# A change to a kernel

A Trainium2 kernel in raw Bass. Each change is traced through the code before it is run; then its result is given, and at the end why.

## The inputs

From the reference program:

~~~python
kernel_name = 'mk_dlrm_tower_d1_rec_r8_09a21f'
~~~

The reference program's inputs, by name, type and shape:

~~~text
dense_ctx: float32 [1024, 16]
ids: int32 [1024, 32]
tbl_0: float32 [1000, 64]
tbl_1: float32 [1000, 64]
tbl_2: float32 [12500, 64]
tbl_3: float32 [1250, 64]
tbl_4: float32 [125000, 64]
tbl_5: float32 [125000, 64]
tbl_6: float32 [1000, 64]
tbl_7: float32 [1250, 64]
tbl_8: float32 [125000, 64]
tbl_9: float32 [1000, 64]
tbl_10: float32 [12500, 64]
tbl_11: float32 [12500, 64]
tbl_12: float32 [1000, 64]
tbl_13: float32 [1250, 64]
tbl_14: float32 [1250, 64]
tbl_15: float32 [1250, 64]
tbl_16: float32 [12500, 64]
tbl_17: float32 [12500, 64]
tbl_18: float32 [1250, 64]
tbl_19: float32 [1000, 64]
tbl_20: float32 [1250, 64]
tbl_21: float32 [12500, 64]
tbl_22: float32 [12500, 64]
tbl_23: float32 [1000, 64]
tbl_24: float32 [1250, 64]
tbl_25: float32 [1250, 64]
tbl_26: float32 [12500, 64]
tbl_27: float32 [1000, 64]
tbl_28: float32 [1000, 64]
tbl_29: float32 [1000, 64]
tbl_30: float32 [1000, 64]
tbl_31: float32 [1000, 64]
W_top1: float32 [512, 512]
b_top1: float32 [512]
W_top2: float32 [512, 256]
b_top2: float32 [256]
W_top3: float32 [256, 1]
L0_rec_W: float32 [496, 64, 64]
~~~

## The kernel

This version passes the check below.

~~~python
from contextlib import ExitStack
import numpy as np
import concourse.bass as bass
from concourse import mybir
ALU = mybir.AluOpType
ACT = mybir.ActivationFunctionType
F32 = mybir.dt.float32
F32R = mybir.dt.float32r
P = 128
B = 1024
F = 32
D = 64
FP = F // 2
HB = 512
HALVES = B // HB
BT = HB // P
NPAIR = F * (F - 1) // 2
NCTX = 16
STEPS = FP * HALVES
UNITS = 2 * NPAIR // 4 + FP // 2
CHUNK = 64
CHUNKS = UNITS // CHUNK
H1, H2 = 512, 256
MLP_BANKS = H1 // P + H2 // P + 1
RING = 3
REDUCE_LAG = 2
REDUCE_BATCH = 3
PRODS = REDUCE_LAG + REDUCE_BATCH
RAW = 2
WSLOTS = 4
GATHERS = 4
X_RING = 4
X_SLOTS = 20
RESIDENT = 6
PIECE = 8
SHARED = (13, 7)
FREE = (13, 9)
DVE_PIECES = 1
X_LATEST = 11
X_AHEAD = 6
X_APART = 4
LO_AFTER = (1, 3)
ROWS_AFTER = 2
ROWS_AT_ONCE = FP + 4
MLP_STEPS = (2, 3, 4)
def first_pair(i):
    return sum(F - 1 - a for a in range(i))
def step_of(g):
    return g // FP, FP - 1 - g % FP
def resident(g):
    return g % FP < RESIDENT
def fields_to_split(g):
    h, m = step_of(g)
    return [i for i in (2 * m + 1, 2 * m) if i < F - 1 and not (h and resident(g))]
def pool_splits(piece):
    g, i, a, n = piece
    h, s = divmod(g, FP)
    return s >= FREE[h] or (s >= SHARED[h] and a >= DVE_PIECES * PIECE)
def pieces_of_field(i):
    pairs = F - 1 - i
    return [(a, min(PIECE, pairs - a)) for a in range(0, pairs, PIECE)]
def groups_of_step(m):
    return [m] + list(range(FP - 1, m, -1))
def row_fields():
    rows = []
    for g in range(FP):
        m = step_of(g)[1]
        for k in groups_of_step(m):
            if k == m:
                rows.append((NPAIR + m, first_pair(2 * m)))
            else:
                for i in (2 * m, 2 * m + 1):
                    a = first_pair(i) + 2 * k - i - 1
                    rows.append((a, a + 1))
    return rows
def z_row(u):
    return 32 * (u % 4) + 2 * (u % CHUNK // 4)
def w1_rows():
    index = np.zeros((P, CHUNKS), np.int32)
    for u, (a, b) in enumerate(row_fields()):
        index[z_row(u), u // CHUNK] = a
        index[z_row(u) + 1, u // CHUNK] = b
    return index
def make_plan():
    groups, pieces, prepare = [], [], []
    units = 0
    for g in range(STEPS):
        for k in groups_of_step(step_of(g)[1]):
            groups.append((g, k, units))
            units += 1 if k == step_of(g)[1] else 2
        mine = []
        for i in fields_to_split(g):
            for a, n in pieces_of_field(i):
                mine.append(("split_w", len(pieces)))
                pieces.append((g, i, a, n))
        prepare.append((mine, [("transpose", g), ("split_x", (g, 0)), ("split_x", (g, 1))]))
    first = [next(G for G, x in enumerate(groups) if x[0] == g) for g in range(STEPS)] + [len(groups)]
    before = [[] for _ in groups]
    rows = [(odd, t) for odd in (0, 1) for t in range(BT)]
    for g in range(STEPS):
        w, x = prepare[g]
        if g == 0:
            before[0] += [("gather", (a, *row)) for a in range(GATHERS + 1) for row in rows] + w + x
            continue
        begin, end = first[g - 1], first[g]
        if g > FP // 2:
            end -= 2
        if g <= FP:
            rows_at = min(end, begin + 1)
            at = max(rows_at, end - X_LATEST)
        else:
            at = rows_at = min(end, max(first[g - X_RING + 1], end - X_AHEAD, at + X_APART))
        for n, piece in enumerate(w):
            before[begin + n * (end - begin) // len(w)].append(piece)
        before[at] += x[:1]
        if g + GATHERS < STEPS:
            for n, row in enumerate(rows):
                spot = rows_at + (ROWS_AFTER + n if g + GATHERS > ROWS_AT_ONCE else 0)
                before[spot].append(("gather", (g + GATHERS, *row)))
            if g + GATHERS == FP:
                before[rows_at].append(("gather_w1", 0))
        for late, split in zip(LO_AFTER, x[1:]):
            before[min(end, at + late)].append(split)
    plan, done, diagonal = [("context", h) for h in range(HALVES)], 0, -1
    def reduce_up_to(n):
        nonlocal done
        while done < n:
            plan.append(("reduce", done))
            done += 1
    for G, (g, k, u) in enumerate(groups):
        h, m = step_of(g)
        if k == m:
            reduce_up_to(diagonal + 1)
            diagonal = G
            if h and g % FP in MLP_STEPS:
                reduce_up_to(first[FP])
                n = MLP_STEPS.index(g % FP) + 1
                plan += [("layer1_early", 0)] * (n == 1) + [(f"layer{n}", 0)]
        plan += before[G]
        plan.append(("project", G))
        if G + 1 - done >= REDUCE_LAG + REDUCE_BATCH:
            reduce_up_to(done + REDUCE_BATCH)
    plan.append(("layer1_early", HALVES - 1))
    reduce_up_to(len(groups))
    plan += [(f"layer{n}", HALVES - 1) for n in (1, 2, 3)]
    return plan, groups, pieces
def dlrm_tower(nc, dense_ctx, ids, tables, W, W1, b1, W2, b2, W3, w1_index, out):
    plan, groups, pieces = make_plan()
    last_of_chunk = {}
    for G, (g, k, u) in enumerate(groups):
        n = 1 if k == step_of(g)[1] else 2
        for x in range(u, u + n):
            if x % CHUNK == CHUNK - 1:
                last_of_chunk[G] = x // CHUNK
    ctx = ExitStack()
    with ctx:
        def sb(name, shape, dt=F32):
            return ctx.enter_context(nc.sbuf_tensor(name, shape, dt))
        def sem(name):
            return ctx.enter_context(nc.semaphore(name))
        ids_sb = sb("ids_sb", [P, HALVES * BT, F], mybir.dt.int32)
        w1_index_sb = sb("w1_index_sb", [P, CHUNKS], mybir.dt.int32)
        context_rows = sb("context_rows", [P, HALVES * BT, NCTX])
        gathered = sb("gathered", [P, GATHERS, BT, 2, D])
        raw_w = sb("raw_w", [D, RAW, F - 1, D])
        w_split = sb("w_split", [P, WSLOTS, F, D], F32R)
        w_resident = sb("w_resident", [P, 2 * RESIDENT ** 2, D], F32R)
        x_hi = sb("x_hi", [P, X_RING, 2, HB], F32R)
        x_lo = sb("x_lo", [P, X_RING, 2, HB], F32R)
        X = sb("X", [P, X_SLOTS, HB])
        products = sb("products", [P, PRODS, 2, HB])
        diagonal = sb("diagonal", [P, HALVES, HB])
        ident = sb("ident", [P, P])
        ones_window = sb("ones_window", [P, 62])
        diag_window = sb("diag_window", [P, FP, 62])
        z = sb("z", [P, CHUNKS, HB])
        h1 = sb("h1", [P, H1 // P, HB])
        h2 = sb("h2", [P, H2 // P, HB])
        w1_sb = sb("w1_sb", [P, CHUNKS, H1])
        w2_sb = sb("w2_sb", [P, H1 // P, H2])
        w3_sb = sb("w3_sb", [P, H2 // P])
        b1_sb = sb("b1_sb", [P, H1 // P])
        b2_sb = sb("b2_sb", [P, H2 // P])
        y = h1[0:1, 0, :]
        left = ctx.enter_context(nc.psum_tensor("left", [P, RING, 2, HB], F32))
        xT = ctx.enter_context(nc.psum_tensor("xT", [P, HB], F32))
        z_sum = ctx.enter_context(nc.psum_tensor("z_sum", [P, HB], F32))
        ids_loaded = sem("ids_loaded")
        index_loaded = sem("index_loaded")
        context_loaded = sem("context_loaded")
        w1_loaded = sem("w1_loaded")
        mlp_loaded = sem("mlp_loaded")
        raw_loaded = [sem(f"raw_loaded{r}") for r in range(RAW)]
        rows_gathered = [sem(f"rows_gathered{r}") for r in range(GATHERS)]
        constants_zeroed = sem("constants_zeroed")
        ident_ready = sem("ident_ready")
        windows_ready = sem("windows_ready")
        diagonal_zeroed = sem("diagonal_zeroed")
        split_zeroed = sem("split_zeroed")
        transposed = sem("transposed")
        context_placed = sem("context_placed")
        x_hi_natural = sem("x_hi_natural")
        x_copied = sem("x_copied")
        x_lo_natural = sem("x_lo_natural")
        x_hi_doubled = sem("x_hi_doubled")
        x_lo_doubled = sem("x_lo_doubled")
        w_hi_ready = sem("w_hi_ready")
        w_lo_by_dve = sem("w_lo_by_dve")
        w_lo_by_pool = sem("w_lo_by_pool")
        projected = sem("projected")
        multiplied = sem("multiplied")
        reduced = sem("reduced")
        z_copied = sem("z_copied")
        layer_summed = sem("layer_summed")
        layer_copied = sem("layer_copied")
        y_stored = sem("y_stored")
        slot, freed, use, mlp_banks = {}, [], 0, 0
        for what, n in plan:
            if what == "project":
                slot[what, n] = use
                freed.append((multiplied, n + 1))
                use += 1
            elif what in ("layer1_early", "layer2", "layer3"):
                for piece in range(2 if what == "layer1_early" else 1):
                    slot[what.removesuffix("_early"), n, piece] = use
                    mlp_banks += 1 if what == "layer3" else 2
                    freed.append((layer_copied, mlp_banks))
                    use += 1
        def claim(eng, n):
            if n >= RING:
                eng.wait_ge(*freed[n - RING])
            return n % RING
        def groups_through(g):
            return sum(1 for x in groups if x[0] <= g)
        diag_group = [next(G for G, x in enumerate(groups) if x[0] == g) for g in range(STEPS)]
        last_use = {}
        for G, (g, k, u) in enumerate(groups):
            last_use[step_of(g)[0], k] = G
        def units_through(G):
            g, k, u = groups[G]
            return u + (1 if k == step_of(g)[1] else 2)
        loads = [(g, i) for g in range(STEPS) for i in fields_to_split(g)]
        last_piece = {x[:2]: n for n, x in enumerate(pieces)}
        def weights(g, i, part, cell, n):
            s = g % FP
            if resident(g):
                at = 2 * (s * s + (s + 1) * (i % 2)) + cell
                return w_resident[part, at:at + n, :]
            return w_split[part, i % WSLOTS, cell:cell + n, :]
        def wait_w_lo(eng, n):
            by_pool = sum(pool_splits(x) for x in pieces[:n + 1])
            by_dve = n + 1 - by_pool
            if by_pool:
                eng.wait_ge(w_lo_by_pool, by_pool)
            if by_dve:
                eng.wait_ge(w_lo_by_dve, by_dve)
        def x_slot(h, k):
            return (FP * h + FP - 1 - k) % X_SLOTS
        block = ctx.enter_context(nc.Block())
        def split_w_lo(eng, n, made):
            g, i, a, pairs = pieces[n]
            load = loads.index((g, i))
            eng.wait_ge(w_hi_ready, n + 1)
            cell = a + 1 - i % 2
            eng.tensor_tensor(weights(g, i, slice(D, P), cell, pairs), raw_w[:, load % RAW, a:a + pairs, :],
                              weights(g, i, slice(0, D), cell, pairs).bitcast(F32), ALU.subtract).then_inc(made, 1)
        @block.sync
        def _(sp):
            sp.dma_start(ids_sb[:, :, :], ids.rearrange("(t p) f -> p t f", p=P)).then_inc(ids_loaded, 16)
            sp.dma_start(context_rows[:, :, :], dense_ctx.rearrange("(t p) f -> p t f", p=P)).then_inc(context_loaded, 16)
            sp.dma_start(w1_index_sb[:, :], w1_index).then_inc(index_loaded, 16)
            for n, (g, i) in enumerate(loads):
                if n >= RAW:
                    wait_w_lo(sp, last_piece[loads[n - RAW]])
                a, pairs = first_pair(i), F - 1 - i
                sp.dma_start(raw_w[:, n % RAW, 0:pairs, :],
                             W[a:a + pairs].rearrange("p d e -> d p e")).then_inc(raw_loaded[n % RAW], 16)
                if n == 6:
                    sp.dma_start(w2_sb[:, :, :], W2.rearrange("(c p) n -> p c n", p=P)).then_inc(mlp_loaded, 16)
                    with nc.allow_non_contiguous_dma(reason="a few hundred words"):
                        sp.dma_start(w3_sb[:, :], W3.rearrange("(c p) n -> p (c n)", p=P)).then_inc(mlp_loaded, 16)
                        sp.dma_start(b1_sb[:, :], b1.rearrange("(c p) -> p c", p=P)).then_inc(mlp_loaded, 16)
                        sp.dma_start(b2_sb[:, :], b2.rearrange("(c p) -> p c", p=P)).then_inc(mlp_loaded, 16)
            for h in range(HALVES):
                sp.wait_ge(layer_copied, MLP_BANKS * (h + 1))
                sp.dma_start(out[h * HB:(h + 1) * HB, :].rearrange("b o -> o b"), y).then_inc(y_stored, 16)
            sp.wait_ge(y_stored, 16 * HALVES)
        @block.gpsimd
        def _(pool):
            nc.gpsimd.memset(ident[:, :], 0.0).then_inc(constants_zeroed, 1)
            nc.gpsimd.memset(ones_window[:, :], 0.0).then_inc(constants_zeroed, 1)
            nc.gpsimd.memset(diag_window[:, :, :], 0.0).then_inc(constants_zeroed, 1)
            pool.wait_ge(constants_zeroed, 3)
            nc.gpsimd.affine_select(out=ident[:, :], in_=ident[:, :], compare_op=ALU.not_equal, fill=1.0, base=0,
                                    pattern=[[-1, P]], channel_multiplier=1).then_inc(ident_ready, 1)
            pool.wait_ge(ids_loaded, 16)
            def gather(g, odd, t):
                h, m = step_of(g)
                f = 2 * m + odd
                if g >= GATHERS and (odd, t) == (0, 0):
                    pool.wait_ge(transposed, HALVES + g - GATHERS + 1)
                pool.indirect_dma_start(
                    out=gathered[:, g % GATHERS, t, odd, :], out_offset=None, in_=tables[f],
                    in_offset=bass.IndirectOffsetOnAxis(ap=ids_sb[:, h * BT + t, f:f + 1], axis=0),
                ).then_inc(rows_gathered[g % GATHERS], 16)
            def gather_w1():
                pool.wait_ge(index_loaded, 16)
                for c in range(CHUNKS):
                    pool.indirect_dma_start(
                        out=w1_sb[:, c, :], out_offset=None, in_=W1,
                        in_offset=bass.IndirectOffsetOnAxis(ap=w1_index_sb[:, c:c + 1], axis=0),
                    ).then_inc(w1_loaded, 16)
            for what, n in plan:
                if what == "gather":
                    gather(*n)
                elif what == "gather_w1":
                    gather_w1()
                elif what == "split_w" and pool_splits(pieces[n]):
                    split_w_lo(pool, n, w_lo_by_pool)
        @block.vector
        def _(dve):
            nc.vector.memset(diagonal[:, :, :], 0.0).then_inc(diagonal_zeroed, 1)
            nc.vector.memset(w_split[:, 0:WSLOTS:2, 0, :].bitcast(F32), 0.0).then_inc(split_zeroed, 1)
            for g in range(RESIDENT):
                zeros = weights(g, 2 * step_of(g)[1], slice(0, P), 0, 1)
                nc.vector.memset(zeros.bitcast(F32), 0.0).then_inc(split_zeroed, 1)
            dve.wait_ge(constants_zeroed, 3)
            nc.vector.memset(ones_window[0:D, 30:31], 1.0).then_inc(windows_ready, 1)
            nc.vector.memset(ones_window[D:P, 31:32], 1.0).then_inc(windows_ready, 1)
            nc.vector.memset(diag_window[D:P, :, 31:32], 1.0).then_inc(windows_ready, 1)
            dve.wait_ge(ident_ready, 1)
            nc.vector.tensor_copy(diag_window[0:NCTX, :, 30], ident[0:NCTX, 0:FP]).then_inc(windows_ready, 1)
            def split_x(g, odd):
                dve.wait_ge(x_hi_natural, 2 * (g + 1))
                dve.wait_ge(x_copied, g + 1)
                h, m = step_of(g)
                if g >= X_RING:
                    dve.wait_ge(projected, groups_through(g - X_RING))
                at = slice(D * odd, D * odd + D)
                nc.vector.tensor_tensor(x_lo[at, g % X_RING, odd, :], X[at, x_slot(h, m), :],
                                        x_hi[at, g % X_RING, odd, :].bitcast(F32),
                                        ALU.subtract).then_inc(x_lo_natural, 1)
            def multiply(G):
                g, k, u = groups[G]
                h, m = step_of(g)
                s = slot["project", G] % RING
                dve.wait_ge(projected, G + 1)
                if k == m:
                    if g % FP == 0:
                        dve.wait_ge(context_placed, h + 1)
                    else:
                        dve.wait_ge(reduced, units_through(diag_group[g - 1]))
                    nc.vector.tensor_tensor(diagonal[D:P, h, :], left[D:P, s, 0, :], X[D:P, x_slot(h, k), :],
                                            ALU.mult).then_inc(multiplied, 1)
                    return
                if G >= PRODS:
                    dve.wait_ge(reduced, units_through(G - PRODS))
                nc.vector.tensor_tensor(products[:, G % PRODS, :, :], left[:, s, :, :],
                                        X[:, x_slot(h, k):x_slot(h, k) + 1, :].to_broadcast([P, 2, HB]),
                                        ALU.mult).then_inc(multiplied, 1)
            for what, n in plan:
                if what == "split_x":
                    split_x(*n)
                elif what == "split_w" and not pool_splits(pieces[n]):
                    split_w_lo(dve, n, w_lo_by_dve)
                elif what == "project":
                    multiply(n)
        @block.scalar
        def _(act):
            def place_context(h):
                act.wait_ge(transposed, h + 1)
                act.wait_ge(diagonal_zeroed, 1)
                nc.scalar.activation(diagonal[0:NCTX, h, :], xT[0:NCTX, :], ACT.Copy).then_inc(context_placed, 1)
            def read_transposed(g):
                h, m = step_of(g)
                act.wait_ge(transposed, HALVES + g + 1)
                if g >= X_RING:
                    act.wait_ge(projected, groups_through(g - X_RING))
                for odd in (0, 1):
                    at = slice(D * odd, D * odd + D)
                    nc.scalar.activation(x_hi[at, g % X_RING, odd, :], xT[at, :], ACT.Copy).then_inc(x_hi_natural, 1)
                if g >= X_SLOTS:
                    act.wait_ge(multiplied, last_use[step_of(g - X_SLOTS)] + 1)
                nc.scalar.activation(X[:, x_slot(h, m), :], xT[:, :], ACT.Copy).then_inc(x_copied, 1)
                for odd in (0, 1):
                    at, other = slice(D * odd, D * odd + D), slice(D - D * odd, P - D * odd)
                    nc.scalar.activation(x_hi[other, g % X_RING, odd, :], xT[at, :], ACT.Copy).then_inc(x_hi_doubled, 1)
            def double_lo(g, odd):
                act.wait_ge(x_lo_natural, 2 * g + odd + 1)
                at, other = slice(D * odd, D * odd + D), slice(D - D * odd, P - D * odd)
                nc.scalar.activation(x_lo[other, g % X_RING, odd, :], x_lo[at, g % X_RING, odd, :].bitcast(F32),
                                     ACT.Copy).then_inc(x_lo_doubled, 1)
            def round_w(n):
                g, i, a, pairs = pieces[n]
                load = loads.index((g, i))
                act.wait_ge(raw_loaded[load % RAW], 16 * (load // RAW + 1))
                if g >= 2:
                    act.wait_ge(projected, groups_through(g - 2))
                nc.scalar.activation(weights(g, i, slice(0, D), a + 1 - i % 2, pairs),
                                     raw_w[:, load % RAW, a:a + pairs, :], ACT.Copy).then_inc(w_hi_ready, 1)
            def copy_z(G):
                c = last_of_chunk[G]
                act.wait_ge(reduced, CHUNK * (c + 1))
                if c >= CHUNKS:
                    act.wait_ge(layer_summed, MLP_BANKS * (c // CHUNKS - 1) + H1 // P)
                nc.scalar.activation(z[:, c % CHUNKS, :], z_sum[:, :], ACT.Copy).then_inc(z_copied, 1)
            def relu(what, h, piece):
                s = slot[what, h, piece] % RING
                n = MLP_BANKS * h + {"layer1": 0, "layer2": H1 // P}[what] + 2 * piece
                act.wait_ge(mlp_loaded, 64)
                if what == "layer1" and h:
                    act.wait_ge(y_stored, 16 * h)
                for j in (0, 1):
                    c = 2 * piece + j
                    to, bias = (h1, b1_sb) if what == "layer1" else (h2, b2_sb)
                    act.wait_ge(layer_summed, n + j + 1)
                    nc.scalar.activation(to[:, c, :], left[:, s, j, :], ACT.Relu,
                                         bias=bias[:, c:c + 1]).then_inc(layer_copied, 1)
            for what, n in plan:
                if what == "context":
                    place_context(n)
                elif what == "transpose":
                    read_transposed(n)
                elif what == "split_x":
                    double_lo(*n)
                elif what == "split_w":
                    round_w(n)
                elif what == "reduce" and n in last_of_chunk:
                    copy_z(n)
                elif what in ("layer1", "layer2"):
                    for piece in range(2 if what == "layer1" else 1):
                        relu(what, n, piece)
                elif what == "layer3":
                    act.wait_ge(layer_summed, MLP_BANKS * (n + 1))
                    nc.scalar.activation(y, left[0:1, slot[what, n, 0] % RING, 0, :],
                                         ACT.Copy).then_inc(layer_copied, 1)
        @block.tensor
        def _(pe):
            def transpose_context(h):
                if h == 0:
                    pe.wait_ge(ident_ready, 1)
                    pe.wait_ge(context_loaded, 16)
                else:
                    pe.wait_ge(context_placed, h)
                for t in range(BT):
                    ins = nc.tensor.transpose(xT[0:NCTX, t * P:(t + 1) * P], context_rows[:, h * BT + t, :], ident[:, :])
                ins.then_inc(transposed, 1)
            def transpose_x(g):
                pe.wait_ge(rows_gathered[g % GATHERS], 16 * 2 * BT * (g // GATHERS + 1))
                if g == 0:
                    pe.wait_ge(context_placed, HALVES)
                else:
                    pe.wait_ge(x_hi_doubled, 2 * g)
                for t in range(BT):
                    ins = nc.tensor.transpose(xT[:, t * P:(t + 1) * P],
                                              gathered[:, g % GATHERS, t, :, :].rearrange("p a d -> p (a d)"), ident[:, :])
                ins.then_inc(transposed, 1)
            def project(G):
                g, k, u = groups[G]
                m = step_of(g)[1]
                if k == m:
                    pe.wait_ge(x_hi_doubled, 2 * (g + 1))
                    pe.wait_ge(x_lo_doubled, 2 * (g + 1))
                    if fields_to_split(g):
                        wait_w_lo(pe, last_piece[g, 2 * m])
                    pe.wait_ge(split_zeroed, 1 + RESIDENT)
                s = claim(pe, slot["project", G])
                for odd in ([0] if k == m else [0, 1]):
                    w = weights(g, 2 * m + odd, slice(0, P), 2 * (k - m - odd), 2).rearrange("p a e -> p (a e)")
                    nc.tensor.matmul(left[:, s, odd, :], w, x_hi[:, g % X_RING, odd, :], start=True, stop=False)
                    ins = nc.tensor.matmul(left[:, s, odd, :], w, x_lo[:, g % X_RING, odd, :], start=False, stop=True)
                ins.then_inc(projected, 1)
            def reduce(G):
                g, k, u = groups[G]
                h, m = step_of(g)
                if G == 0:
                    pe.wait_ge(windows_ready, 4)
                pe.wait_ge(multiplied, G + 1)
                told = 0
                for j in range(1 if k == m else 2):
                    v = u + j
                    q, t = v % 4, v % CHUNK // 4
                    if v % CHUNK == 0 and v:
                        pe.wait_ge(z_copied, v // CHUNK)
                    window = diag_window[:, m, :] if k == m else ones_window[:, :]
                    ins = nc.tensor.matmul(z_sum[32 * q:32 * q + 32, :], window[:, 30 - 2 * t:62 - 2 * t],
                                           diagonal[:, h, :] if k == m else products[:, G % PRODS, j, :],
                                           start=(t == 0), stop=(t == CHUNK // 4 - 1))
                    if v % CHUNK == CHUNK - 1 and v + 1 < units_through(G):
                        ins.then_inc(reduced, 1)
                        told += 1
                ins.then_inc(reduced, j + 1 - told)
            def layer1(h, early):
                pe.wait_ge(w1_loaded, 16 * CHUNKS)
                pe.wait_ge(z_copied, CHUNKS * (h + 1) - early)
                for piece in (0, 1):
                    s = claim(pe, slot["layer1", h, piece]) if early else slot["layer1", h, piece] % RING
                    for j in (0, 1):
                        n = 2 * piece + j
                        for c in range(CHUNKS - 1) if early else [CHUNKS - 1]:
                            ins = nc.tensor.matmul(left[:, s, j, :], w1_sb[:, c, n * P:(n + 1) * P], z[:, c, :],
                                                   start=(c == 0), stop=(c == CHUNKS - 1))
                        if not early:
                            ins.then_inc(layer_summed, 1)
            def layer2(h):
                pe.wait_ge(mlp_loaded, 64)
                s = claim(pe, slot["layer2", h, 0])
                for n in range(H2 // P):
                    for c in range(H1 // P):
                        if n == 0:
                            pe.wait_ge(layer_copied, MLP_BANKS * h + c + 1)
                        ins = nc.tensor.matmul(left[:, s, n, :], w2_sb[:, c, n * P:(n + 1) * P], h1[:, c, :],
                                               start=(c == 0), stop=(c == H1 // P - 1))
                    ins.then_inc(layer_summed, 1)
            def layer3(h):
                s = claim(pe, slot["layer3", h, 0])
                for c in range(H2 // P):
                    pe.wait_ge(layer_copied, MLP_BANKS * h + H1 // P + c + 1)
                    ins = nc.tensor.matmul(left[0:1, s, 0, :], w3_sb[:, c:c + 1], h2[:, c, :],
                                           start=(c == 0), stop=(c == H2 // P - 1))
                ins.then_inc(layer_summed, 1)
            for what, n in plan:
                if what == "context":
                    transpose_context(n)
                elif what == "transpose":
                    transpose_x(n)
                elif what == "project":
                    project(n)
                elif what == "reduce":
                    reduce(n)
                elif what in ("layer1_early", "layer1"):
                    layer1(n, what == "layer1_early")
                elif what == "layer2":
                    layer2(n)
                elif what == "layer3":
                    layer3(n)
def kernel(**inputs):
    import concourse.bacc as _bacc
    from concourse.bass_utils import run_bass_kernel_spmd as _run
    nc = _bacc.Bacc("TRN2", target_bir_lowering=False, num_devices=1)
    arrays = {}
    def given(name, a):
        a = np.ascontiguousarray(a)
        arrays[f"in_{name}_dram"] = a
        return nc.dram_tensor(f"in_{name}_dram", a.shape, mybir.dt.from_np(a.dtype), kind="ExternalInput").ap()
    tables = [given(f"tbl_{f}", inputs[f"tbl_{f}"]) for f in range(F)]
    args = [given(n, inputs[n]) for n in ("L0_rec_W", "W_top1", "b_top1", "W_top2", "b_top2", "W_top3")]
    ctx_and_ids = [given(n, inputs[n]) for n in ("dense_ctx", "ids")]
    index = given("w1_rows", w1_rows())
    out = nc.dram_tensor("out_0_dram", (B, 1), F32, kind="ExternalOutput").ap()
    dlrm_tower(nc, *ctx_and_ids, tables, *args, index, out)
    r = _run(nc, [arrays], core_ids=[0])
    return r.results[0]["out_0_dram"]
~~~

## The check

Each version is built for the chip and then run in the instruction-level simulator with its race detector on. The run must end, and the outputs must be finite and agree with the reference within bounds. A version can fail by a data race, a semaphore race, a deadlock, NaN or inf, wrong values, a read of memory that it has not written, or a refusal by the build. The simulator fills memory that was never written with NaN and refuses most reads of bytes that still belong to an earlier tile.

## Change 1, to the kernel above

~~~diff
--- before.py
+++ after.py
@@ -5,7 +5,6 @@
 ALU = mybir.AluOpType
 ACT = mybir.ActivationFunctionType
 F32 = mybir.dt.float32
-F32R = mybir.dt.float32r
 P = 128
 B = 1024
 F = 32
@@ -24,41 +23,20 @@
 MLP_BANKS = H1 // P + H2 // P + 1
 RING = 3
 REDUCE_LAG = 2
-REDUCE_BATCH = 3
-PRODS = REDUCE_LAG + REDUCE_BATCH
-RAW = 2
-WSLOTS = 4
+TURN = 8
+PRODS = 8
+DIAGS = 2
 GATHERS = 4
-X_RING = 4
-X_SLOTS = 20
-RESIDENT = 6
-PIECE = 8
-SHARED = (13, 7)
-FREE = (13, 9)
-DVE_PIECES = 1
-X_LATEST = 11
-X_AHEAD = 6
-X_APART = 4
-LO_AFTER = (1, 3)
-ROWS_AFTER = 2
-ROWS_AT_ONCE = FP + 4
+X_SLOTS = 24
+X_AHEAD = 2
 MLP_STEPS = (2, 3, 4)
 def first_pair(i):
     return sum(F - 1 - a for a in range(i))
 def step_of(g):
     return g // FP, FP - 1 - g % FP
-def resident(g):
-    return g % FP < RESIDENT
-def fields_to_split(g):
-    h, m = step_of(g)
-    return [i for i in (2 * m + 1, 2 * m) if i < F - 1 and not (h and resident(g))]
-def pool_splits(piece):
-    g, i, a, n = piece
-    h, s = divmod(g, FP)
-    return s >= FREE[h] or (s >= SHARED[h] and a >= DVE_PIECES * PIECE)
-def pieces_of_field(i):
-    pairs = F - 1 - i
-    return [(a, min(PIECE, pairs - a)) for a in range(0, pairs, PIECE)]
+def w_base(m):
+    return sum(F - 2 * a for a in range(m))
+W_COLUMNS = w_base(FP)
 def groups_of_step(m):
     return [m] + list(range(FP - 1, m, -1))
 def row_fields():
@@ -82,46 +60,18 @@
         index[z_row(u) + 1, u // CHUNK] = b
     return index
 def make_plan():
-    groups, pieces, prepare = [], [], []
-    units = 0
+    groups, units = [], []
     for g in range(STEPS):
         for k in groups_of_step(step_of(g)[1]):
-            groups.append((g, k, units))
-            units += 1 if k == step_of(g)[1] else 2
-        mine = []
-        for i in fields_to_split(g):
-            for a, n in pieces_of_field(i):
-                mine.append(("split_w", len(pieces)))
-                pieces.append((g, i, a, n))
-        prepare.append((mine, [("transpose", g), ("split_x", (g, 0)), ("split_x", (g, 1))]))
+            for j in range(1 if k == step_of(g)[1] else 2):
+                units.append((len(groups), j))
+            groups.append((g, k, len(units) - (1 if k == step_of(g)[1] else 2)))
     first = [next(G for G, x in enumerate(groups) if x[0] == g) for g in range(STEPS)] + [len(groups)]
     before = [[] for _ in groups]
-    rows = [(odd, t) for odd in (0, 1) for t in range(BT)]
-    for g in range(STEPS):
-        w, x = prepare[g]
-        if g == 0:
-            before[0] += [("gather", (a, *row)) for a in range(GATHERS + 1) for row in rows] + w + x
-            continue
-        begin, end = first[g - 1], first[g]
-        if g > FP // 2:
-            end -= 2
-        if g <= FP:
-            rows_at = min(end, begin + 1)
-            at = max(rows_at, end - X_LATEST)
-        else:
-            at = rows_at = min(end, max(first[g - X_RING + 1], end - X_AHEAD, at + X_APART))
-        for n, piece in enumerate(w):
-            before[begin + n * (end - begin) // len(w)].append(piece)
-        before[at] += x[:1]
-        if g + GATHERS < STEPS:
-            for n, row in enumerate(rows):
-                spot = rows_at + (ROWS_AFTER + n if g + GATHERS > ROWS_AT_ONCE else 0)
-                before[spot].append(("gather", (g + GATHERS, *row)))
-            if g + GATHERS == FP:
-                before[rows_at].append(("gather_w1", 0))
-        for late, split in zip(LO_AFTER, x[1:]):
-            before[min(end, at + late)].append(split)
-    plan, done, diagonal = [("context", h) for h in range(HALVES)], 0, -1
+    before[0].append(("transpose", 0))
+    for g in range(1, STEPS):
+        before[max(first[g - 1], first[g] - X_AHEAD)].append(("transpose", g))
+    plan, done = [("context", h) for h in range(HALVES)], 0
     def reduce_up_to(n):
         nonlocal done
         while done < n:
@@ -129,29 +79,21 @@
             done += 1
     for G, (g, k, u) in enumerate(groups):
         h, m = step_of(g)
-        if k == m:
-            reduce_up_to(diagonal + 1)
-            diagonal = G
-            if h and g % FP in MLP_STEPS:
-                reduce_up_to(first[FP])
-                n = MLP_STEPS.index(g % FP) + 1
-                plan += [("layer1_early", 0)] * (n == 1) + [(f"layer{n}", 0)]
+        if k == m and h and g % FP in MLP_STEPS:
+            reduce_up_to(len(units) // HALVES)
+            n = MLP_STEPS.index(g % FP) + 1
+            plan += [("layer1_early", 0)] * (n == 1) + [(f"layer{n}", 0)]
         plan += before[G]
         plan.append(("project", G))
-        if G + 1 - done >= REDUCE_LAG + REDUCE_BATCH:
-            reduce_up_to(done + REDUCE_BATCH)
+        ready = groups[max(G + 1 - REDUCE_LAG, 0)][2]
+        if ready - done >= TURN:
+            reduce_up_to(done + TURN)
     plan.append(("layer1_early", HALVES - 1))
-    reduce_up_to(len(groups))
+    reduce_up_to(len(units))
     plan += [(f"layer{n}", HALVES - 1) for n in (1, 2, 3)]
-    return plan, groups, pieces
+    return plan, groups, units
 def dlrm_tower(nc, dense_ctx, ids, tables, W, W1, b1, W2, b2, W3, w1_index, out):
-    plan, groups, pieces = make_plan()
-    last_of_chunk = {}
-    for G, (g, k, u) in enumerate(groups):
-        n = 1 if k == step_of(g)[1] else 2
-        for x in range(u, u + n):
-            if x % CHUNK == CHUNK - 1:
-                last_of_chunk[G] = x // CHUNK
+    plan, groups, units = make_plan()
     ctx = ExitStack()
     with ctx:
         def sb(name, shape, dt=F32):
@@ -162,14 +104,10 @@
         w1_index_sb = sb("w1_index_sb", [P, CHUNKS], mybir.dt.int32)
         context_rows = sb("context_rows", [P, HALVES * BT, NCTX])
         gathered = sb("gathered", [P, GATHERS, BT, 2, D])
-        raw_w = sb("raw_w", [D, RAW, F - 1, D])
-        w_split = sb("w_split", [P, WSLOTS, F, D], F32R)
-        w_resident = sb("w_resident", [P, 2 * RESIDENT ** 2, D], F32R)
-        x_hi = sb("x_hi", [P, X_RING, 2, HB], F32R)
-        x_lo = sb("x_lo", [P, X_RING, 2, HB], F32R)
+        w_sb = sb("w_sb", [P, W_COLUMNS, D])
         X = sb("X", [P, X_SLOTS, HB])
         products = sb("products", [P, PRODS, 2, HB])
-        diagonal = sb("diagonal", [P, HALVES, HB])
+        diagonal = sb("diagonal", [P, HALVES, DIAGS, HB])
         ident = sb("ident", [P, P])
         ones_window = sb("ones_window", [P, 62])
         diag_window = sb("diag_window", [P, FP, 62])
@@ -190,23 +128,16 @@
         context_loaded = sem("context_loaded")
         w1_loaded = sem("w1_loaded")
         mlp_loaded = sem("mlp_loaded")
-        raw_loaded = [sem(f"raw_loaded{r}") for r in range(RAW)]
+        w_loaded = [sem(f"w_loaded{m}") for m in range(FP)]
         rows_gathered = [sem(f"rows_gathered{r}") for r in range(GATHERS)]
         constants_zeroed = sem("constants_zeroed")
         ident_ready = sem("ident_ready")
         windows_ready = sem("windows_ready")
         diagonal_zeroed = sem("diagonal_zeroed")
-        split_zeroed = sem("split_zeroed")
+        w_zeroed = sem("w_zeroed")
         transposed = sem("transposed")
         context_placed = sem("context_placed")
-        x_hi_natural = sem("x_hi_natural")
         x_copied = sem("x_copied")
-        x_lo_natural = sem("x_lo_natural")
-        x_hi_doubled = sem("x_hi_doubled")
-        x_lo_doubled = sem("x_lo_doubled")
-        w_hi_ready = sem("w_hi_ready")
-        w_lo_by_dve = sem("w_lo_by_dve")
-        w_lo_by_pool = sem("w_lo_by_pool")
         projected = sem("projected")
         multiplied = sem("multiplied")
         reduced = sem("reduced")
@@ -230,52 +161,28 @@
             if n >= RING:
                 eng.wait_ge(*freed[n - RING])
             return n % RING
-        def groups_through(g):
-            return sum(1 for x in groups if x[0] <= g)
         diag_group = [next(G for G, x in enumerate(groups) if x[0] == g) for g in range(STEPS)]
-        last_use = {}
+        final_group = {}
         for G, (g, k, u) in enumerate(groups):
-            last_use[step_of(g)[0], k] = G
+            final_group[step_of(g)[0], k] = G
         def units_through(G):
-            g, k, u = groups[G]
-            return u + (1 if k == step_of(g)[1] else 2)
-        loads = [(g, i) for g in range(STEPS) for i in fields_to_split(g)]
-        last_piece = {x[:2]: n for n, x in enumerate(pieces)}
-        def weights(g, i, part, cell, n):
-            s = g % FP
-            if resident(g):
-                at = 2 * (s * s + (s + 1) * (i % 2)) + cell
-                return w_resident[part, at:at + n, :]
-            return w_split[part, i % WSLOTS, cell:cell + n, :]
-        def wait_w_lo(eng, n):
-            by_pool = sum(pool_splits(x) for x in pieces[:n + 1])
-            by_dve = n + 1 - by_pool
-            if by_pool:
-                eng.wait_ge(w_lo_by_pool, by_pool)
-            if by_dve:
-                eng.wait_ge(w_lo_by_dve, by_dve)
+            return groups[G + 1][2] if G + 1 < len(groups) else len(units)
         def x_slot(h, k):
             return (FP * h + FP - 1 - k) % X_SLOTS
         block = ctx.enter_context(nc.Block())
-        def split_w_lo(eng, n, made):
-            g, i, a, pairs = pieces[n]
-            load = loads.index((g, i))
-            eng.wait_ge(w_hi_ready, n + 1)
-            cell = a + 1 - i % 2
-            eng.tensor_tensor(weights(g, i, slice(D, P), cell, pairs), raw_w[:, load % RAW, a:a + pairs, :],
-                              weights(g, i, slice(0, D), cell, pairs).bitcast(F32), ALU.subtract).then_inc(made, 1)
         @block.sync
         def _(sp):
             sp.dma_start(ids_sb[:, :, :], ids.rearrange("(t p) f -> p t f", p=P)).then_inc(ids_loaded, 16)
             sp.dma_start(context_rows[:, :, :], dense_ctx.rearrange("(t p) f -> p t f", p=P)).then_inc(context_loaded, 16)
             sp.dma_start(w1_index_sb[:, :], w1_index).then_inc(index_loaded, 16)
-            for n, (g, i) in enumerate(loads):
-                if n >= RAW:
-                    wait_w_lo(sp, last_piece[loads[n - RAW]])
-                a, pairs = first_pair(i), F - 1 - i
-                sp.dma_start(raw_w[:, n % RAW, 0:pairs, :],
-                             W[a:a + pairs].rearrange("p d e -> d p e")).then_inc(raw_loaded[n % RAW], 16)
-                if n == 6:
+            for m in range(FP - 1, -1, -1):
+                for i in (2 * m, 2 * m + 1):
+                    if i < F - 1:
+                        a, pairs, odd = first_pair(i), F - 1 - i, i % 2
+                        column = w_base(m) + 1 + odd
+                        sp.dma_start(w_sb[D * odd:D * odd + D, column:column + pairs, :],
+                                     W[a:a + pairs].rearrange("p d e -> d p e")).then_inc(w_loaded[m], 16)
+                if m == FP // 2:
                     sp.dma_start(w2_sb[:, :, :], W2.rearrange("(c p) n -> p c n", p=P)).then_inc(mlp_loaded, 16)
                     with nc.allow_non_contiguous_dma(reason="a few hundred words"):
                         sp.dma_start(w3_sb[:, :], W3.rearrange("(c p) n -> p (c n)", p=P)).then_inc(mlp_loaded, 16)
@@ -288,9 +195,7 @@
         @block.gpsimd
         def _(pool):
             nc.gpsimd.memset(ident[:, :], 0.0).then_inc(constants_zeroed, 1)
-            nc.gpsimd.memset(ones_window[:, :], 0.0).then_inc(constants_zeroed, 1)
-            nc.gpsimd.memset(diag_window[:, :, :], 0.0).then_inc(constants_zeroed, 1)
-            pool.wait_ge(constants_zeroed, 3)
+            pool.wait_ge(constants_zeroed, 1)
             nc.gpsimd.affine_select(out=ident[:, :], in_=ident[:, :], compare_op=ALU.not_equal, fill=1.0, base=0,
                                     pattern=[[-1, P]], channel_multiplier=1).then_inc(ident_ready, 1)
             pool.wait_ge(ids_loaded, 16)
@@ -303,54 +208,42 @@
                     out=gathered[:, g % GATHERS, t, odd, :], out_offset=None, in_=tables[f],
                     in_offset=bass.IndirectOffsetOnAxis(ap=ids_sb[:, h * BT + t, f:f + 1], axis=0),
                 ).then_inc(rows_gathered[g % GATHERS], 16)
-            def gather_w1():
-                pool.wait_ge(index_loaded, 16)
-                for c in range(CHUNKS):
-                    pool.indirect_dma_start(
-                        out=w1_sb[:, c, :], out_offset=None, in_=W1,
-                        in_offset=bass.IndirectOffsetOnAxis(ap=w1_index_sb[:, c:c + 1], axis=0),
-                    ).then_inc(w1_loaded, 16)
-            for what, n in plan:
-                if what == "gather":
-                    gather(*n)
-                elif what == "gather_w1":
-                    gather_w1()
-                elif what == "split_w" and pool_splits(pieces[n]):
-                    split_w_lo(pool, n, w_lo_by_pool)
+            for g in range(STEPS):
+                if g == FP:
+                    pool.wait_ge(index_loaded, 16)
+                    for c in range(CHUNKS):
+                        pool.indirect_dma_start(
+                            out=w1_sb[:, c, :], out_offset=None, in_=W1,
+                            in_offset=bass.IndirectOffsetOnAxis(ap=w1_index_sb[:, c:c + 1], axis=0),
+                        ).then_inc(w1_loaded, 16)
+                for odd in (0, 1):
+                    for t in range(BT):
+                        gather(g, odd, t)
         @block.vector
         def _(dve):
-            nc.vector.memset(diagonal[:, :, :], 0.0).then_inc(diagonal_zeroed, 1)
-            nc.vector.memset(w_split[:, 0:WSLOTS:2, 0, :].bitcast(F32), 0.0).then_inc(split_zeroed, 1)
-            for g in range(RESIDENT):
-                zeros = weights(g, 2 * step_of(g)[1], slice(0, P), 0, 1)
-                nc.vector.memset(zeros.bitcast(F32), 0.0).then_inc(split_zeroed, 1)
-            dve.wait_ge(constants_zeroed, 3)
+            nc.vector.memset(ones_window[:, :], 0.0).then_inc(windows_ready, 1)
+            nc.vector.memset(diag_window[:, :, :], 0.0).then_inc(windows_ready, 1)
+            nc.vector.memset(diagonal[:, :, :, :], 0.0).then_inc(diagonal_zeroed, 1)
+            for m in range(FP):
+                nc.vector.memset(w_sb[0:D, w_base(m), :], 0.0).then_inc(w_zeroed, 1)
+            dve.wait_ge(windows_ready, 2)
             nc.vector.memset(ones_window[0:D, 30:31], 1.0).then_inc(windows_ready, 1)
             nc.vector.memset(ones_window[D:P, 31:32], 1.0).then_inc(windows_ready, 1)
             nc.vector.memset(diag_window[D:P, :, 31:32], 1.0).then_inc(windows_ready, 1)
             dve.wait_ge(ident_ready, 1)
             nc.vector.tensor_copy(diag_window[0:NCTX, :, 30], ident[0:NCTX, 0:FP]).then_inc(windows_ready, 1)
-            def split_x(g, odd):
-                dve.wait_ge(x_hi_natural, 2 * (g + 1))
-                dve.wait_ge(x_copied, g + 1)
-                h, m = step_of(g)
-                if g >= X_RING:
-                    dve.wait_ge(projected, groups_through(g - X_RING))
-                at = slice(D * odd, D * odd + D)
-                nc.vector.tensor_tensor(x_lo[at, g % X_RING, odd, :], X[at, x_slot(h, m), :],
-                                        x_hi[at, g % X_RING, odd, :].bitcast(F32),
-                                        ALU.subtract).then_inc(x_lo_natural, 1)
             def multiply(G):
                 g, k, u = groups[G]
                 h, m = step_of(g)
                 s = slot["project", G] % RING
+                dve.wait_ge(x_copied, g + 1)
                 dve.wait_ge(projected, G + 1)
                 if k == m:
-                    if g % FP == 0:
-                        dve.wait_ge(context_placed, h + 1)
+                    if g % FP < DIAGS:
+                        dve.wait_ge(context_placed, DIAGS * (h + 1))
                     else:
-                        dve.wait_ge(reduced, units_through(diag_group[g - 1]))
-                    nc.vector.tensor_tensor(diagonal[D:P, h, :], left[D:P, s, 0, :], X[D:P, x_slot(h, k), :],
+                        dve.wait_ge(reduced, units_through(diag_group[g - DIAGS]))
+                    nc.vector.tensor_tensor(diagonal[D:P, h, g % DIAGS, :], left[D:P, s, 0, :], X[D:P, x_slot(h, k), :],
                                             ALU.mult).then_inc(multiplied, 1)
                     return
                 if G >= PRODS:
@@ -359,47 +252,22 @@
                                         X[:, x_slot(h, k):x_slot(h, k) + 1, :].to_broadcast([P, 2, HB]),
                                         ALU.mult).then_inc(multiplied, 1)
             for what, n in plan:
-                if what == "split_x":
-                    split_x(*n)
-                elif what == "split_w" and not pool_splits(pieces[n]):
-                    split_w_lo(dve, n, w_lo_by_dve)
-                elif what == "project":
+                if what == "project":
                     multiply(n)
         @block.scalar
         def _(act):
             def place_context(h):
                 act.wait_ge(transposed, h + 1)
                 act.wait_ge(diagonal_zeroed, 1)
-                nc.scalar.activation(diagonal[0:NCTX, h, :], xT[0:NCTX, :], ACT.Copy).then_inc(context_placed, 1)
-            def read_transposed(g):
+                for d in range(DIAGS):
+                    nc.scalar.activation(diagonal[0:NCTX, h, d, :], xT[0:NCTX, :], ACT.Copy).then_inc(context_placed, 1)
+            def copy_x(g):
                 h, m = step_of(g)
                 act.wait_ge(transposed, HALVES + g + 1)
-                if g >= X_RING:
-                    act.wait_ge(projected, groups_through(g - X_RING))
-                for odd in (0, 1):
-                    at = slice(D * odd, D * odd + D)
-                    nc.scalar.activation(x_hi[at, g % X_RING, odd, :], xT[at, :], ACT.Copy).then_inc(x_hi_natural, 1)
                 if g >= X_SLOTS:
-                    act.wait_ge(multiplied, last_use[step_of(g - X_SLOTS)] + 1)
+                    act.wait_ge(multiplied, final_group[step_of(g - X_SLOTS)] + 1)
                 nc.scalar.activation(X[:, x_slot(h, m), :], xT[:, :], ACT.Copy).then_inc(x_copied, 1)
-                for odd in (0, 1):
-                    at, other = slice(D * odd, D * odd + D), slice(D - D * odd, P - D * odd)
-                    nc.scalar.activation(x_hi[other, g % X_RING, odd, :], xT[at, :], ACT.Copy).then_inc(x_hi_doubled, 1)
-            def double_lo(g, odd):
-                act.wait_ge(x_lo_natural, 2 * g + odd + 1)
-                at, other = slice(D * odd, D * odd + D), slice(D - D * odd, P - D * odd)
-                nc.scalar.activation(x_lo[other, g % X_RING, odd, :], x_lo[at, g % X_RING, odd, :].bitcast(F32),
-                                     ACT.Copy).then_inc(x_lo_doubled, 1)
-            def round_w(n):
-                g, i, a, pairs = pieces[n]
-                load = loads.index((g, i))
-                act.wait_ge(raw_loaded[load % RAW], 16 * (load // RAW + 1))
-                if g >= 2:
-                    act.wait_ge(projected, groups_through(g - 2))
-                nc.scalar.activation(weights(g, i, slice(0, D), a + 1 - i % 2, pairs),
-                                     raw_w[:, load % RAW, a:a + pairs, :], ACT.Copy).then_inc(w_hi_ready, 1)
-            def copy_z(G):
-                c = last_of_chunk[G]
+            def copy_z(c):
                 act.wait_ge(reduced, CHUNK * (c + 1))
                 if c >= CHUNKS:
                     act.wait_ge(layer_summed, MLP_BANKS * (c // CHUNKS - 1) + H1 // P)
@@ -420,13 +288,9 @@
                 if what == "context":
                     place_context(n)
                 elif what == "transpose":
-                    read_transposed(n)
-                elif what == "split_x":
-                    double_lo(*n)
-                elif what == "split_w":
-                    round_w(n)
-                elif what == "reduce" and n in last_of_chunk:
-                    copy_z(n)
+                    copy_x(n)
+                elif what == "reduce" and n % CHUNK == CHUNK - 1:
+                    copy_z(n // CHUNK)
                 elif what in ("layer1", "layer2"):
                     for piece in range(2 if what == "layer1" else 1):
                         relu(what, n, piece)
@@ -441,55 +305,49 @@
                     pe.wait_ge(ident_ready, 1)
                     pe.wait_ge(context_loaded, 16)
                 else:
-                    pe.wait_ge(context_placed, h)
+                    pe.wait_ge(context_placed, DIAGS * h)
                 for t in range(BT):
                     ins = nc.tensor.transpose(xT[0:NCTX, t * P:(t + 1) * P], context_rows[:, h * BT + t, :], ident[:, :])
                 ins.then_inc(transposed, 1)
             def transpose_x(g):
                 pe.wait_ge(rows_gathered[g % GATHERS], 16 * 2 * BT * (g // GATHERS + 1))
                 if g == 0:
-                    pe.wait_ge(context_placed, HALVES)
+                    pe.wait_ge(context_placed, DIAGS * HALVES)
                 else:
-                    pe.wait_ge(x_hi_doubled, 2 * g)
+                    pe.wait_ge(x_copied, g)
                 for t in range(BT):
                     ins = nc.tensor.transpose(xT[:, t * P:(t + 1) * P],
                                               gathered[:, g % GATHERS, t, :, :].rearrange("p a d -> p (a d)"), ident[:, :])
                 ins.then_inc(transposed, 1)
             def project(G):
                 g, k, u = groups[G]
-                m = step_of(g)[1]
+                h, m = step_of(g)
                 if k == m:
-                    pe.wait_ge(x_hi_doubled, 2 * (g + 1))
-                    pe.wait_ge(x_lo_doubled, 2 * (g + 1))
-                    if fields_to_split(g):
-                        wait_w_lo(pe, last_piece[g, 2 * m])
-                    pe.wait_ge(split_zeroed, 1 + RESIDENT)
+                    pe.wait_ge(x_copied, g + 1)
+                    if h == 0:
+                        pe.wait_ge(w_loaded[m], 32 if m < FP - 1 else 16)
+                    if g == 0:
+                        pe.wait_ge(w_zeroed, FP)
                 s = claim(pe, slot["project", G])
                 for odd in ([0] if k == m else [0, 1]):
-                    w = weights(g, 2 * m + odd, slice(0, P), 2 * (k - m - odd), 2).rearrange("p a e -> p (a e)")
-                    nc.tensor.matmul(left[:, s, odd, :], w, x_hi[:, g % X_RING, odd, :], start=True, stop=False)
-                    ins = nc.tensor.matmul(left[:, s, odd, :], w, x_lo[:, g % X_RING, odd, :], start=False, stop=True)
+                    part, column = slice(D * odd, D * odd + D), w_base(m) + 2 * (k - m)
+                    ins = nc.tensor.matmul(left[:, s, odd, :], w_sb[part, column:column + 2, :].rearrange("p a e -> p (a e)"),
+                                           X[part, x_slot(h, m), :], start=True, stop=True)
                 ins.then_inc(projected, 1)
-            def reduce(G):
+            def reduce(v):
+                G, j = units[v]
                 g, k, u = groups[G]
                 h, m = step_of(g)
-                if G == 0:
-                    pe.wait_ge(windows_ready, 4)
+                if v == 0:
+                    pe.wait_ge(windows_ready, 6)
                 pe.wait_ge(multiplied, G + 1)
-                told = 0
-                for j in range(1 if k == m else 2):
-                    v = u + j
-                    q, t = v % 4, v % CHUNK // 4
-                    if v % CHUNK == 0 and v:
-                        pe.wait_ge(z_copied, v // CHUNK)
-                    window = diag_window[:, m, :] if k == m else ones_window[:, :]
-                    ins = nc.tensor.matmul(z_sum[32 * q:32 * q + 32, :], window[:, 30 - 2 * t:62 - 2 * t],
-                                           diagonal[:, h, :] if k == m else products[:, G % PRODS, j, :],
-                                           start=(t == 0), stop=(t == CHUNK // 4 - 1))
-                    if v % CHUNK == CHUNK - 1 and v + 1 < units_through(G):
-                        ins.then_inc(reduced, 1)
-                        told += 1
-                ins.then_inc(reduced, j + 1 - told)
+                if v % CHUNK == 0 and v:
+                    pe.wait_ge(z_copied, v // CHUNK)
+                q, t = v % 4, v % CHUNK // 4
+                window = diag_window[:, m, :] if k == m else ones_window[:, :]
+                nc.tensor.matmul(z_sum[32 * q:32 * q + 32, :], window[:, 30 - 2 * t:62 - 2 * t],
+                                 diagonal[:, h, g % DIAGS, :] if k == m else products[:, G % PRODS, j, :],
+                                 start=(t == 0), stop=(t == CHUNK // 4 - 1)).then_inc(reduced, 1)
             def layer1(h, early):
                 pe.wait_ge(w1_loaded, 16 * CHUNKS)
                 pe.wait_ge(z_copied, CHUNKS * (h + 1) - early)
~~~

### Trace

1. The diff, in order.
   - Constants: F32R, RAW, WSLOTS, X_RING, RESIDENT and the split constants go. TURN=8, PRODS 5→8, DIAGS=2, X_SLOTS 20→24 and X_AHEAD=2 come in.
   - Helpers: `w_base`, `W_COLUMNS` replace the piece functions.
   - `make_plan`: `units` becomes a list of (G, j), reduce items are per unit, transposes are placed by X_AHEAD, and `reduce_up_to(diagonal + 1)` goes.
   - Buffers: `w_sb` replaces five; `products` and `diagonal` grow.
   - Semaphores: `w_loaded[m]` and `w_zeroed` are new; the split and doubling ones go.
   - SP: loads W straight into `w_sb`. Pool: gathers in a plain loop, with fewer memsets.
   - DVE: memsets the windows, `diagonal` and zero columns; `multiply` uses `g % DIAGS`.
   - ACT: `copy_x` makes one copy. PE: fp32 `project` with K=64, per-unit `reduce`.

2. Space. W_COLUMNS = 32+30+...+2 = 272, so `w_sb` takes 272·256 = 69632 bytes per partition. Others: X 49152, products 32768, diagonal 8192, gathered 8192, z 8192, h1 8192, w1 8192, h2 4096, w2 4096, diag_window 3968, ids 1024, context_rows 512, ident 512, ones_window 248, index, w3 and biases 48. The total is 207016. The Trainium skill's SBUF page gives about 208 KiB usable. It fits with about 5,800 bytes spare.

3. Weight layout. For m=15 the base is 270 and only field 30 is loaded, at column 271; `w_loaded[15]` reaches 16, matching `32 if m < FP - 1 else 16`. For m=0 the base is 0; field 0 fills columns 1..31 of partitions 0-63 and field 1 fills columns 2..31 of partitions 64-127. `project` reads columns `w_base(m) + 2 * (k - m)` and the next one. At k=m only odd=0 runs, reading the zero column (`w_zeroed` is awaited to 16) and the pair (2m, 2m+1). Odd=1 starts at base+2 or later, so the unwritten cells at base and base+1 of the upper half are never read. The zero memsets and the loads touch disjoint columns.

4. Operand legality. `w_sb[part, ...]` and `X[part, ...]` both start at partition 0 or 64, both fp32, with K=64, M=128, N=512. Could the two row tiles collide in a bank? The PSUM page warns about different row tiles writing one bank at once. Odd=0 writes bank (s,0) and odd=1 writes (s,1), and a reuse of slot s passes `claim`. This closes.

5. Windows and constants. DVE makes two memsets incrementing `windows_ready`, waits for 2, then makes four more writes; `reduce` waits for 6. Pool's only zeroing is `ident`, with `constants_zeroed` 1. The `diagonal` memset is followed by `diagonal_zeroed`, which `place_context` awaits before writing both d copies, four increments in all. `transpose_x(0)` waits for 4 and `transpose_context(1)` for 2. Counts agree.

6. X reuse. `x_slot` is g % 24, so only g=24..31 reuse slots 0..7, the X of g=0..7 (m=15..8). `copy_x(24)` waits for `multiplied` ≥ `final_group[0,15]`+1 = 122. G=121 lies in step 15, long after the projections that read that X as the moving operand. `transpose_x(g)` waits for `x_copied` ≥ g before overwriting xT. This closes.

7. Gathers. Pool's loop waits `transposed` ≥ HALVES+g-3 from g=4 on, so g=4 waits for 3, which transpose 0 supplies. `rows_gathered[r]` is awaited at 128 per turn, and the next turn is issued only after the transpose that waited. This closes.

8. The plan, by hand. Groups: G0 (g=0, diagonal, u=0); G1 (g=1, diagonal, u=1); G2 (u=2); G3 (g=2, diagonal, u=4); G4 (u=5); G5 (u=7); G6 (g=3, diagonal, u=9). After `project` G, `ready = groups[max(G + 1 - REDUCE_LAG, 0)][2]` is the u of G-1:
   - G=2: 1; G=3: 2; G=4: 4; G=5: 5; G=6: 7; G=7: 9.
   
   The condition `ready - done >= TURN` first holds at G=7. The first reduce item therefore stands after `project(7)`.

9. Products ring. Does the larger turn starve `products`? `multiply(G)` waits `reduced` ≥ u(G-7). PE must satisfy it before `project(G+3)`. After `project(G+2)`, done ≥ u(G+1)-7, and the eight groups G-7..G hold at least 8 units, so u(G+1)-7 ≥ u(G-7)+1. The product slots close.

10. Diagonal ring. `multiply` of a diagonal with `g % FP >= DIAGS` waits `reduced, units_through(diag_group[g - DIAGS])`. The first such group is G3 (g=2): `diag_group[0]` is 0 and `units_through(0)` is `groups[1][2]` = 1. So `multiply(3)` needs `reduced` ≥ 1, which only `reduce(0)` on PE gives.
    
    When does PE reach `reduce(0)`? By step 8, after `project(6)` and `project(7)`. `project(6)` calls `claim` with n=6, since no layer item precedes it: it waits on `freed[3]`, which is `(multiplied, 4)`. Four increments of `multiplied` need `multiply(3)` finished, because DVE runs in plan order and each `multiply` increments once.
    
    So PE stands at `project(6)` for `multiplied` ≥ 4, DVE stands in `multiply(3)` for `reduced` ≥ 1, and `reduce(0)` lies behind `project(6)` on PE's queue.

11. Could another item break the cycle? The items placed before G6 are transposes only, and PE's queue does not pull a later matmul past a wait. ACT and Pool never increment `reduced` or `multiplied`. The deleted lines `if k == m: reduce_up_to(diagonal + 1)` put the previous diagonal's reduction ahead of each new diagonal's projection; the new loop calls `reduce_up_to` at a diagonal only for `h` with `g % FP in MLP_STEPS`. No printed line puts a reduction earlier. The cycle does not depend on timing.

12. Remaining places. `copy_z(4)` waits for `layer_summed` ≥ 4, which layer1 of half 0 supplies at g=18. `reduce(64)` waits for `z_copied` 1, whose `copy_z(0)` stands in the plan at unit 63. `layer1_early(1)` waits for `z_copied` ≥ 7, chunk 6 ending at unit 447, while about 504 units are reduced there. These add no earlier failure.

13. Weighing. Space, layout, operands, gathers and slot reuse close. Before `project(6)` there is no unordered access or unwritten read. The circular wait of step 10 is met in the first few groups on every schedule: the two-deep diagonal ring needs unit 0 reduced before G3's multiply, while the TURN rule holds every reduction until after `project(7)` and the three-slot PSUM ring stops PE at `project(6)`. The forecast is a deadlock.

Verdict before the run: it deadlocks (chance of passing: 3 in 100).

### Result

The version deadlocked.

~~~text
DeadlockException: Deadlock detected!
simulate(): machine quiescent with 30 timeline(s) still parked — deadlock:
  core 0 I-2042: parked on SemWait { wait: SyncWait { sync_type: semaphore, id: 130, ant_name: Some("transposed"), wait_mode: sem_ge_imm, wait_value: Some(7), wait_reg: None }, receive_overhead_ns: 8 }
  core 0 I-2220: parked on SemWait { wait: SyncWait { sync_type: semaphore, id: 134, ant_name: Some("multiplied"), wait_mode: sem_ge_imm, wait_value: Some(4), wait_reg: None }, receive_overhead_ns: 29 }
[cut]
~~~

## Trying a fix

Step 10 found this fault: `multiplied` at 4 is PE's `claim` in `project(6)`; `transposed` at 7 is Pool's gather for g=8, stalled behind PE with six transposes issued. A repair can place the reduction each diagonal slot's reuse awaits before that reuse's projection.

~~~diff
--- before.py
+++ after.py
@@ -80,4 +80,6 @@
     for G, (g, k, u) in enumerate(groups):
         h, m = step_of(g)
+        if k == m and g >= DIAGS:
+            reduce_up_to(groups[first[g - DIAGS]][2] + 1)
         if k == m and h and g % FP in MLP_STEPS:
             reduce_up_to(len(units) // HALVES)
~~~

Each awaited diagonal unit is now reduced before the projection of the group that reuses its slot: unit 0 before `project(3)`, unit 1 before `project(6)`, unit 4 before `project(10)`. The products ring keeps its bound, since reductions only move earlier, and TURN still batches the rest. Space is unchanged. At g=18, `reduce(256)` waits for `copy_z(3)`, whose plan item comes earlier. The remaining risk is a later fault that the early stop hid. Chance of passing: 88 in 100.

The patched version passed the check.

The pass confirms the cure in the simulator; it was not run on a chip. No change goal is lost. The added call puts in unit 0 before `project(3)`, unit 1 before `project(6)`, units 250 to 256 before `project(139)` and unit 257 before `project(142)`; elsewhere it adds nothing, and `TURN` batches the rest. The second half needs it too: without it `multiply(139)` waits for `reduced` at 257, while unit 256 lies behind layer 2's `claim`, which waits for `multiplied` at 140. "is Pool's gather for g=8" is unproven: `copy_x(4)` waits for 7 too. "reductions only move earlier" is false: units 2 to 7 move from after `project(7)` to after `project(8)`. The products bound survives, as `ready - done` stays below 8 after each projection's turn.

## Why change 1 failed

The rule comes from the code: two in-order streams must not each wait for an item that lies behind the other's wait. The original kernel was protected by `reduce_up_to(diagonal + 1)`, which the change removed. The Trainium skill's hang page lists unsatisfiable waits as a cause of hangs, so a chip would hang too (not run).

The trace in hindsight. Step 10 decided it, using the plan from step 8; both hold. Recounted and agreeing: 272 weight columns, 207016 bytes, group 121 with its wait of 122, and the 504 reduced units.

The first result settles the deadlock only. The space total, weight layout, X reuse and layer counts get support from the patched version, which leaves those lines as they are. Step 12's 504 belongs to the failing plan, since the added call alters the cadence.

To carry over. When a change batches a consumer's work on an in-order engine, check each ring whose slots that work frees: for every reuse, confirm that the freeing item precedes in that engine's plan any instruction that waits, directly or through other waits, on that reuse.
